# A change to a kernel

A Trainium2 kernel in raw Bass. Each change is traced through the code before it is run; then its result is given, and at the end why.

## The inputs

The reference program's inputs, by name, type and shape:

~~~text
x: float32 [32, 32, 512]
ctx_768: float32 [32, 257, 384]
mask_BxS_bk0: bool [32, 32]
L0_xattn_Wq: float32 [512, 512]
L0_xattn_Wkv: float32 [1024, 384]
L0_attn_Wq: float32 [512, 1024]
L0_attn_bq: float32 [1024]
L0_attn_Wk: float32 [512, 1024]
L0_attn_bk: float32 [1024]
L0_attn_Wv: float32 [512, 1024]
L0_attn_bv: float32 [1024]
L0_attn_Wb: float32 [512, 16]
L0_attn_bb: float32 [16]
L0_attn_Wfd: float32 [512, 16]
L0_attn_bfd: float32 [16]
L0_attn_fast_decay_bias: float32 [16]
L0_attn_Wsd: float32 [512, 16]
L0_attn_bsd: float32 [16]
L0_attn_slow_decay_bias: float32 [16]
L0_attn_Wfg: float32 [512, 16]
L0_attn_bfg: float32 [16]
L0_attn_Wsg: float32 [512, 16]
L0_attn_bsg: float32 [16]
L0_attn_Wg: float32 [512, 1024]
L0_attn_bg: float32 [1024]
L0_attn_onorm_w: float32 [64]
L0_attn_Wo: float32 [1024, 512]
L0_attn_bo: float32 [512]
L0_attn_resonance_flux: float32 []
L0_ffn_router_w: float32 [512, 8]
L0_ffn_gate_proj: float32 [8, 512, 1408]
L0_ffn_up_proj: float32 [8, 512, 1408]
L0_ffn_down_proj: float32 [8, 1408, 512]
~~~

## The kernel

This version passes the check below. Parts that the changes do not touch are left out, as marked.

~~~python
from contextlib import ExitStack, contextmanager
import concourse.bass as bass
from concourse import mybir
F32 = mybir.dt.float32
F32R = mybir.dt.float32r
U8 = mybir.dt.uint8
I32 = mybir.dt.int32
ALU = mybir.AluOpType
ACT = mybir.ActivationFunctionType
AX = mybir.AxisListType
P = 128
B, N, C = 32, 32, 512
TOK = B * N
NT = TOK // P
BT = P // N
KC = C // P
M, CY = 257, 384
KY = CY // P
HX, DX = 16, 32
HG = P // DX
H, DK = 16, 64
HC = H * DK // P
HALF = TOK // 2
TH = HALF // P
SG = B * H // P
BS = P // H
W = 8
NZ = 10
QT = BS * N
# ... lines 30 to 32 left out
E, F = 8, 1408
FC = F // P
BLK = 256
RING = 4
NB = -(-F // BLK)
TILES = (2 * TOK + E * (P - 1)) // P
NG = 5
# ... lines 40 to 43 left out
    def sem(name):
        made.append(nc.alloc_semaphore(name))
        return made[-1]
# ... lines 47 to 49 left out
class Chain:
    def __init__(self, eng, sem):
        self.eng, self.sem, self.n, self.base = eng, sem, 0, 0
    def link(self, ins):
        self.n += 1
        ins.then_inc(self.sem, 1)
        self.eng.wait_ge(self.sem, self.base + self.n)
def layer_norm(nc, tag, x_nat, xnT, ident, psum, row_scale=None, residual_T=None, before=None, after=None, xn=None):
    with ExitStack() as ctx:
        sb = lambda name, shape: ctx.enter_context(nc.sbuf_tensor(tag + name, shape, F32))
        sem = lambda name: ctx.enter_context(nc.semaphore(tag + name))
        stats, mv = sb("stats", [P, NT, 6]), sb("mv", [P, NT, 2])
        var, std, rs = sb("var", [P, NT]), sb("std", [P, NT]), sb("rs", [P, NT])
        xn = xn if xn is not None else sb("xn", [P, NT, C])
        own, added, res_ready, var_ready, std_ready = sem("own"), sem("added"), sem("res"), sem("varr"), sem("stdr")
        xn_ready, tr_done, copied = sem("xnr"), sem("tr"), sem("cp")
        b = before or {}
        with nc.Block() as block:
            @block.sync
            def _(sp):
                if "sync" in b:
                    b["sync"](sp)
            @block.gpsimd
            def _(pool):
                if "gpsimd" in b:
                    b["gpsimd"](pool)
            @block.vector
            def _(dve):
# ... lines 78 to 95 left out
                for t in range(NT):
                    nc.vector.tensor_scalar(xn[:, t, :], x_nat[:, t, :], mv[:, t, 0:1], rs[:, t:t + 1],
                                            ALU.subtract, ALU.mult).then_inc(xn_ready, 1)
            @block.scalar
            def _(act):
                act.wait_ge(var_ready, 1)
                nc.scalar.activation(std[:, :], var[:, :], ACT.Sqrt).then_inc(std_ready, 1)
                for t in range(NT):
                    act.wait_ge(tr_done, t + 1)
                    nc.scalar.copy(xnT[:, :, t * P:(t + 1) * P],
                                   psum[t % 2].rearrange("p (k n) -> p k n", k=KC)).then_inc(copied, 1)
            @block.tensor
            def _(pe):
                if "tensor" in b:
                    b["tensor"](pe)
                if residual_T is not None:
                    for t in range(NT):
                        if t >= 2:
                            pe.wait_ge(added, t - 1)
                        for k in range(KC):
                            mm = pe.transpose(psum[2 + t % 2][:, k * P:(k + 1) * P],
                                              residual_T[:, k, t * P:(t + 1) * P], ident[:, :])
                        mm.then_inc(res_ready, 1)
                for t in range(NT):
                    pe.wait_ge(xn_ready, t + 1)
                    if t >= 2:
                        pe.wait_ge(copied, t - 1)
                    for k in range(KC):
                        mm = pe.transpose(psum[t % 2][:, k * P:(k + 1) * P], xn[:, t, k * P:(k + 1) * P], ident[:, :])
                    mm.then_inc(tr_done, 1)
                if after is not None:
                    pe.wait_ge(copied, NT)
                    after(pe)
def cross_attention(nc, d, ps, ident, x_nat, xnT, mask_scale):
    with ExitStack() as ctx:
        sb = lambda name, shape: ctx.enter_context(nc.sbuf_tensor(name, shape, F32))
        sem = lambda name: ctx.enter_context(nc.semaphore(name))
        wq = sb("xa_wq", [P, KC, C])
        wkv = sb("xa_wkv", [P, KY, 2 * C])
        ctx_last = sb("ctx_last", [P, KY, B])
        v_last = sb("v_last", [B, C])
# ... lines 137 to 154 stand in the diff
            pool.wait_ge(consts, 1)
            nc.gpsimd.affine_select(out=ident[:, :], in_=ident[:, :], compare_op=ALU.not_equal, fill=1.0, base=0,
                                    pattern=[[-1, P]], channel_multiplier=1).then_inc(consts, 1)
            nc.gpsimd.memset(block_mask[:, :, :], 0.0).then_inc(consts, 1)
            pool.wait_ge(consts, 3)
            for h in range(HG):
                nc.gpsimd.memset(block_mask[h * DX:(h + 1) * DX, h, :], 1.0).then_inc(consts, 1)
        def mask_rows(dve, ch):
# ... lines 163 to 182 stand in the diff
                        pe.wait_ge(q_copied, i - 3)
                    for k in range(KC):
# ... lines 185 to 277 stand in the diff
                        mm.then_inc(t_done, 1)
                def apply(b, s, tail, r4):
                    pe.wait_ge(t_copied, (b + 1) * 3)
# ... lines 281 to 325 stand in the diff
                    if not (isinstance(b, int) and b < 2):
                        dve.wait_ge(s_done, (b - 1) * KC)
                    q = qT[:, :, bass.ds(b * N, N)]
                    nc.vector.tensor_tensor(q_blocks[s][:, :, :, :], q[:, :, None, :].to_broadcast([P, KC, HG, N]),
                                            block_mask[:, None, :, :].to_broadcast([P, KC, HG, N]),
                                            ALU.mult).then_inc(qb_done, 1)
                def maxima(b, s):
                    for c in range(KC):
                        dve.wait_ge(s_done, b * KC + c + 1)
                        nc.vector.tensor_reduce(neg_max[s][:, c:c + 1], ps[c][:, 0:M], AX.X, ALU.max,
                                                negate=True).then_inc(max_done, 1)
                def normalize(b, s):
                    dve.wait_ge(exp_done, (b + 1) * KC)
                    nc.vector.reciprocal(total[s][:, :], total[s][:, :]).then_inc(recip_done, 1)
                    dve.wait_ge(recip_done, b + 1)
# ... lines 341 to 350 stand in the diff
                                            block_mask[:, None, :, :].to_broadcast([P, KC, HG, N]),
                                            ALU.mult).then_inc(masked_done, 1)
                    dve.wait_ge(masked_done, b + 1)
# ... lines 354 to 371 stand in the diff
    with ExitStack() as ctx:
        sb = lambda name, shape: ctx.enter_context(nc.sbuf_tensor(name, shape, F32))
        sem = lambda name: ctx.enter_context(nc.semaphore(name))
        w = [sb(f"pw{n}", [P, KC, H * DK]) for n in "kqv"]
        bias = sb("p_bias", [P, 3, HC])
        w_gates = sb("w_gates", [P, KC, NG * H])
        g_bias, g_bias2 = sb("g_bias", [NG * H, 1]), sb("g_bias2", [NG * H, 1])
        head_cols = sb("head_cols", [P, HC, H])
        kqT = sb("kqT", [P, HC, 2, QT])
        vT = sb("vT", [P, HC, QT])
        q_sq = [sb(f"q_sq{s}", [P, QT]) for s in range(2)]
        gates, qq = sb("gates", [NG * H, QT]), sb("qq", [H, QT])
        gram = [sb(f"gram{s}", [P, HC, 2, 3, N]) for s in range(2)]
        v_row = [sb(f"v_row{s}", [P, H * DK]) for s in range(2)]
        bk, prod = sb("r_bk", [P, N, N]), sb("r_solve", [P, 2 * N * N // 4])
        rkq, inv = sb("r_rkq", [P, 2, N]), sb("r_inv", [P, 2, N])
        bk2, rho, kap, tmp = sb("r_bk2", [P, N]), sb("r_rho", [P, N]), sb("r_kap", [P, N]), sb("r_tmp", [P, N])
        cf, mix = sb("r_cf", [P, N, NZ]), sb("r_mix", [P, 3, NZ])
        half_low = sb("r_half_low", [P, W, W])
        w_in = [sem(f"pw_in{n}") for n in "kqvg"]
        zeroed, consts, bias_done = sem("g_zeroed"), sem("p_consts"), sem("g_bias_done")
        pj_done, pj_used, sq_done, qq_mm, qq_used = sem("pj_done"), sem("pj_used"), sem("sq_done"), sem("qq_mm"), sem("qq_used")
# ... lines 394 to 399 left out
        PJ_BANK = [0, 1, 7]
        SPLIT = 22
        def bc(ap, shape):
            return ap.to_broadcast([P] + shape)
        with nc.Block() as block:
            @block.sync
            def _(sp):
                sp.dma_start(w[0][:, :, :], d["Wk"].rearrange("(k p) n -> p k n", p=P)).then_inc(w_in[0], 16)
                for n, name in enumerate(("bk", "bq", "bv")):
                    sp.dma_start(bias[:, n, :], d[name]).then_inc(w_in[0], 16)
                sp.dma_start(w[1][:, :, :], d["Wq"].rearrange("(k p) n -> p k n", p=P)).then_inc(w_in[1], 16)
                for g, name in enumerate(("b", "fd", "sd", "fg", "sg")):
                    sp.dma_start(w_gates[:, :, g * H:(g + 1) * H],
                                 d["W" + name].rearrange("(k p) h -> p k h", p=P)).then_inc(w_in[3], 16)
                    sp.dma_start(g_bias[g * H:(g + 1) * H, :], d["b" + name]).then_inc(w_in[3], 16)
                sp.wait_ge(zeroed, 1)
                sp.dma_start(g_bias2[H:2 * H, :], d["fast_decay_bias"]).then_inc(w_in[3], 16)
                sp.dma_start(g_bias2[2 * H:3 * H, :], d["slow_decay_bias"]).then_inc(w_in[3], 16)
                sp.dma_start(w[2][:, :, :], d["Wv"].rearrange("(k p) n -> p k n", p=P)).then_inc(w_in[2], 16)
                sp.dma_start(rf[:, :], d["rf"].to_broadcast([P, 1])).then_inc(rf_in, 16)
                for q in range(SG):
# ... lines 421 to 428 left out
                    cols = slice(q * QT, (q + 1) * QT)
                    sp.wait_ge(pj_used, (q + 1) * JOBS)
                    sp.wait_ge(qq_used, q + 1)
                    sp.dma_start(d["gates"][0:NG * H, cols], gates[:, :]).then_inc(gates_out, 16)
                    sp.dma_start(d["gates"][NG * H:(NG + 1) * H, cols], qq[:, :]).then_inc(gates_out, 16)
# ... lines 434 to 436 left out
                    for i in range(BS):
                        b = q * BS + i
                        rows = slice(i * H, (i + 1) * H)
                        sp.dma_start(G[rows, q, :, :, :].rearrange("h i e n -> h i (e n)"),
                                     d["gram"][b * N:(b + 1) * N, :].rearrange("i (h e) -> h i e", h=H)).then_inc(loaded[q], 16)
                        sp.dma_start(gt[rows, q, :, :],
# ... lines 443 to 446 left out
            def _(pool):
                nc.gpsimd.memset(g_bias2[:, :], 0.0).then_inc(zeroed, 1)
                nc.gpsimd.memset(head_cols[:, :, :], 0.0).then_inc(consts, 1)
                pool.wait_ge(consts, 1)
                for c in range(HC):
                    for a in range(2):
                        nc.gpsimd.memset(head_cols[a * DK:(a + 1) * DK, c, 2 * c + a:2 * c + a + 1], 1.0).then_inc(consts, 1)
                pool.wait_ge(consts, 1 + 2 * HC)
                nc.gpsimd.memset(half_low[:, :, :], 0.0).then_inc(masked, 1)
                pool.wait_ge(masked, 1)
                for x in range(W):
                    if x:
                        nc.gpsimd.memset(half_low[:, x, 0:x], 1.0).then_inc(masked, 1)
                    nc.gpsimd.memset(half_low[:, x, x:x + 1], 0.5).then_inc(masked, 1)
# ... lines 461 to 463 left out
            def _(pe):
                def sum_squares(q, c):
                    if q == 0 and c == 0:
                        pe.wait_ge(consts, 1 + 2 * HC)
# ... lines 468 to 472 left out
                for q in range(SG):
                    cols = slice(q * QT, (q + 1) * QT)
                    n = q * JOBS
                    for part in (0, 1, 3, 2):
                        if q == 0:
                            pe.wait_ge(w_in[part], [64, 16, 16, 16 * (2 * NG + 2)][part])
                        for c in range(HC if part < 3 else 1):
                            if n >= 3:
                                pe.wait_ge(pj_used, n - 2)
                            for k in range(KC):
                                if part < 3:
                                    mm = pe.matmul(ps[PJ_BANK[n % 3]][:, 0:QT], w[part][:, k, c * P:(c + 1) * P], xnT[:, k, cols],
                                                   start=(k == 0), stop=(k == KC - 1))
                                else:
                                    mm = pe.matmul(ps[PJ_BANK[n % 3]][0:NG * H, 0:QT], w_gates[:, k, :], xnT[:, k, cols],
                                                   start=(k == 0), stop=(k == KC - 1))
                            mm.then_inc(pj_done, 1)
# ... lines 490 to 496 left out
                    for t in (2 * q, 2 * q + 1):
                        tc = tile_cols(t)
                        for j in range(PAIRS):
# ... lines 500 to 503 left out
                            bank = [ps[2 + 2 * (m % 2)], ps[3 + 2 * (m % 2)]]
                            if j < 4:
                                for i in range(2):
                                    for a in range(2):
                                        rows = slice(a * DK, (a + 1) * DK)
                                        mm = pe.matmul(bank[a][:, i * 2 * P:(i + 1) * 2 * P], kqT[rows, 2 * j + i, 0, tc],
                                                       kqT[rows, 2 * j + i, :, tc], start=True, stop=True)
                            elif j < 6:
                                for i in range(4):
                                    for a in range(2):
                                        rows, c = slice(a * DK, (a + 1) * DK), (j - 4) * 4 + i
                                        mm = pe.matmul(bank[a][:, i * P:(i + 1) * P], vT[rows, c, tc], vT[rows, c, tc],
                                                       start=True, stop=True)
                            else:
                                for c in range(HC):
                                    mm = pe.transpose(bank[c // 4][:, (c % 4) * P:(c % 4 + 1) * P], vT[:, c, tc], ident[:, :])
                            mm.then_inc(pair_done, 1)
            def take_pair(eng, copy, a, t, j):
                m = t * PAIRS + j
                eng.wait_ge(pair_done, m + 1)
                bank = ps[2 + 2 * (m % 2) + a]
                used = pair_dve if a == 0 else pair_act
                if j == 0 and t >= 2:
                    eng.wait_ge(gram_out[t % 2], 16 * (t // 2))
                if j == 6:
                    if t >= 2:
                        eng.wait_ge(v_out[t % 2], 16 * (t // 2))
                    copy(v_row[t % 2][:, a * 512:(a + 1) * 512], bank).then_inc(used, 1)
                    return
                for b in range(BT):
                    rows = slice(b * N, (b + 1) * N)
                    if j < 4:
                        dst = gram[t % 2][rows, 2 * j:2 * j + 2, a, 0:2, :]
                        src = bank.rearrange("p (i e b n) -> p i e b n", i=2, e=2, b=BT)[rows, :, :, b, :]
                    else:
                        dst = gram[t % 2][rows, (j - 4) * 4:(j - 3) * 4, a, 2, :]
                        src = bank.rearrange("p (i b n) -> p i b n", i=4, b=BT)[rows, :, b, :]
                    ins = copy(dst, src)
                ins.then_inc(used, 1)
            @block.scalar
            def _(act):
# ... lines 545 to 547 left out
                for q in range(SG):
# ... lines 549 to 551 left out
                    for part in (0, 1, 3, 2):
                        if part == 3 and q:
                            roots(q - 1)
                        for c in range(HC if part < 3 else 1):
# ... lines 556 to 562 left out
                            else:
                                dst = vT[:, c, :] if part == 2 else kqT[:, c, part, :]
                                nc.scalar.activation(dst, ps[PJ_BANK[n % 3]][:, 0:QT], ACT.Silu,
# ... lines 566 to 572 left out
                    for t in (2 * q, 2 * q + 1):
                        for j in range(PAIRS):
                            take_pair(act, nc.scalar.copy, 1, t, j)
                roots(SG - 1)
            @block.vector
            def _(dve):
# ... lines 579 to 607 left out
                def prepare(g):
# ... lines 609 to 618 left out
                    link(tt(tmp[:, :], beta, kap[:, :], ALU.subtract))
# ... lines 620 to 635 left out
                def solve(g, steps):
                    for i in steps:
                        parts, at = [], 0
                        for e, lo in ((1, i), (0, i + 1)):
                            size = i * (N - lo)
                            if size:
                                parts.append((e, lo, prod[:, at:at + size].rearrange("p (j t) -> p j t", j=i)))
                            at += size
                        for e, lo, part in parts:
                            ins = tt(part, bc(bk[:, i, 0:i][:, :, None], [i, N - lo]), bc(G[:, g, i, e, lo:N][:, None, :], [i, N - lo]), ALU.mult)
                        link(ins)
                        for e, lo, part in parts:
                            ins = tt(G[:, g, 0:i, e, lo:N], G[:, g, 0:i, e, lo:N], part, ALU.subtract)
                        link(ins)
                first, rest = range(N - 1, SPLIT, -1), range(SPLIT, 0, -1)
                dve.wait_ge(w_in[3], 16 * (2 * NG + 2))
                tt(g_bias[:, :], g_bias[:, :], g_bias2[:, :], ALU.add).then_inc(bias_done, 1)
                mixing()
                for q in range(SG):
# ... lines 655 to 658 left out
                    if q:
                        prepare(q - 1)
                        solve(q - 1, first)
# ... lines 662 to 672 left out
def recurrence(nc, d, ps, xnT, G, gt, phi, wz, rf, gate):
    with ExitStack() as ctx:
        sb = lambda name, shape: ctx.enter_context(nc.sbuf_tensor(name, shape, F32))
        sem = lambda name: ctx.enter_context(nc.semaphore(name))
# ... lines 677 to 679 left out
        blank = outw[:, 0, 0:C // N, :].rearrange("p j t -> p (j t)")
# ... lines 681 to 696 left out
        with nc.Block() as block:
            @block.sync
            def _(sp):
                sp.dma_start(wg[:, :, :], d["Wg"].rearrange("(k p) n -> p k n", p=P)).then_inc(g_in, 16)
                for c in range(HC):
                    sp.dma_start(bg[:, c, :], d["bg"].rearrange("p c -> c p")[c:c + 1, :],
                                 allow_slow_non_contiguous=True).then_inc(g_in, 16)
                sp.wait_ge(zeroed, 4)
                sp.dma_start(d["x_slots"].rearrange("(s p) c -> p s c", p=P),
                             blank[:, None, :].to_broadcast([P, TILES, C])).then_inc(blank_out, 16)
                sp.wait_ge(blank_out, 16)
                sp.wait_ge(out_done, N * POOL_STEPS)
                for s in range(SG):
                    sp.dma_start(d["outw"][s * P:(s + 1) * P, :], outw[:, s, :, :].rearrange("p j t -> p (j t)")).then_inc(stored, 16)
                sp.wait_ge(stored, 16 * SG)
            @block.gpsimd
            def _(pool):
                nc.gpsimd.memset(z[:, 0:NZ - 1, :], 0.0).then_inc(zeroed, 1)
                nc.gpsimd.memset(z[:, NZ - 1:NZ, :], 1.0).then_inc(zeroed, 1)
                nc.gpsimd.memset(ones[:, :], 1.0).then_inc(zeroed, 1)
                nc.gpsimd.memset(outw[:, :, :, :], 0.0).then_inc(zeroed, 1)
                pool.wait_ge(zeroed, 4)
                pool.wait_ge(blank_out, 16)
                for t in range(N):
                    u, m, n = t % PSI, t + 1, t * POOL_STEPS
                    pool.wait_ge(psi_ready, t + 1)
                    nc.gpsimd.tensor_tensor(cg[:, :, :], cap[u][:, :, :], gt[:, :, 3:5, t].rearrange("p s e -> p e s"),
                                            ALU.mult).then_inc(out_done, 1)
                    pool.wait_ge(out_done, n + 1)
                    nc.gpsimd.tensor_tensor(outs[:, :, :, 0:m], psi[u][:, :, :, 0:m], bc(cg[:, :, :, None], [2, SG, m]),
                                            ALU.mult).then_inc(out_done, 1)
                    pool.wait_ge(out_done, n + 2)
                    nc.gpsimd.tensor_tensor(outsum[:, :, 0:m], outs[:, 0, :, 0:m], outs[:, 1, :, 0:m], ALU.add).then_inc(out_done, 1)
                    pool.wait_ge(out_done, n + 3)
                    nc.gpsimd.tensor_tensor(outw[:, :, 0:m, t], outsum[:, :, 0:m], G[:, :, 0:m, 1, t], ALU.mult).then_inc(out_done, 1)
            @block.tensor
            def _(pe):
                pe.wait_ge(g_in, 16 * (HC + 1))
                pe.wait_ge(zeroed, 3)
                for n in range(2 * NT):
                    t, hf = n // 2, n % 2
                    if n >= 8:
                        pe.wait_ge(g_used, n - 7)
                    for k in range(KC):
                        pe.matmul(ps[n % 8], xnT[:, k, t * P:(t + 1) * P], wg[:, k, hf * 512:(hf + 1) * 512], start=(k == 0), stop=False)
                    pe.matmul(ps[n % 8], ones[:, :], bg[:, hf * 4:(hf + 1) * 4, :].rearrange("o c p -> o (c p)"),
                              start=False, stop=True).then_inc(g_done, 1)
            @block.scalar
            def _(act):
                for t in range(N):
                    act.wait_ge(nm_ready, t + 1)
                    nc.scalar.activation(root[:, :, :], nm[:, :, :], ACT.Sqrt).then_inc(root_ready, 1)
                    n = t - LATE
                    if 0 <= n < 2 * NT:
                        act.wait_ge(g_done, n + 1)
                        nc.scalar.copy(gate[:, n // 2, (n % 2) * 8:(n % 2 + 1) * 8, :].rearrange("p h k -> p (h k)"), ps[n % 8]).then_inc(g_used, 1)
                act.wait_ge(g_used, 2 * NT)
                for t in range(NT):
                    rows = gate[:, t, :, :].rearrange("p h k -> p (h k)")
                    nc.scalar.activation(rows, rows, ACT.Silu)
            @block.vector
            def _(dve):
# ... lines 759 to 763 left out
                for t in range(N):
                    u, m = t % PSI, t + 1
                    if t:
                        link(tt(pr[:, :, :, 0:t], phi[:, :, :, 0:t], bc(G[:, None, :, 0:t, 0, t], [2, SG, t]), ALU.mult))
                        rows = [(x, min(x + W, m), min(x + W, t)) for x in range(0, m, W)]
                        parts, at = [], 0
# ... lines 770 to 804 left out
def outputs(nc, d, ps, ident, x_nat, gate):
    with ExitStack() as ctx:
        sb = lambda name, shape: ctx.enter_context(nc.sbuf_tensor(name, shape, F32))
        sem = lambda name: ctx.enter_context(nc.semaphore(name))
# ... lines 809 to 812 left out
        oT = [sb(f"o_gT{s}", [P, HC, P]) for s in range(2)]
        ss, rms, inv = sb("o_ss", [P, H]), sb("o_rms", [P, H]), [sb(f"o_inv{s}", [P, H]) for s in range(2)]
        w_in, t_in = sem("ow_in"), [sem(f"ot_in{s}") for s in range(2)]
        consts, blocks_zero, x_bias = sem("o_consts"), sem("blocks_zero"), sem("x_bias")
# ... lines 817 to 820 left out
        O_BANK, T_BANK, Y_BANK = 0, 4, 6
        with nc.Block() as block:
            @block.sync
            def _(sp):
                sp.wait_ge(blocks_zero, 2)
                for t in range(NT):
                    s = t % 2
                    if t >= 2:
                        sp.wait_ge(o_done, t - 1)
                    for i in range(BT):
                        b = t * BT + i
                        sp.dma_start(outw[s][i * N:(i + 1) * N, :, i * N:(i + 1) * N],
                                     d["outw"][b * H:(b + 1) * H, :].rearrange("h (j t) -> j h t", j=N)).then_inc(t_in[s], 16)
                    sp.dma_start(v_row[s][:, :, :].rearrange("p h k -> p (h k)"), d["v_rows"][t * P:(t + 1) * P, :]).then_inc(t_in[s], 16)
                    if t == 0:
                        sp.dma_start(wo[:, :, :], d["Wo"].rearrange("(c p) n -> p c n", p=P)).then_inc(w_in, 16)
                        for a in range(2):
                            sp.dma_start(w_norm[a * DK:(a + 1) * DK, :], d["onorm_w"]).then_inc(w_in, 16)
                        sp.dma_start(bo[:, :], d["bo"].to_broadcast([P, C])).then_inc(w_in, 16)
            @block.gpsimd
            def _(pool):
                nc.gpsimd.memset(eps[:, :], EPS).then_inc(consts, 1)
                for s in range(2):
                    nc.gpsimd.memset(outw[s][:, :, :], 0.0).then_inc(blocks_zero, 1)
            @block.tensor
            def _(pe):
                def mix(t):
# ... lines 848 to 852 left out
                    for h in range(H):
                        mm = pe.matmul(ps[O_BANK + 2 * s + h // 8][:, (h % 8) * DK:(h % 8 + 1) * DK], outw[s][:, h, :],
                                       v_row[s][:, h, :], start=True, stop=True)
                    mm.then_inc(o_done, 1)
                def project_out(t):
# ... lines 858 to 861 left out
                    for c in range(HC):
                        mm = pe.transpose(ps[T_BANK + c // 4][:, (c % 4) * P:(c % 4 + 1) * P],
# ... lines 864 to 870 left out
                    for c in range(HC):
                        if c % 4 == 0:
                            pe.wait_ge(oT_done, 2 * t + c // 4 + 1)
                        mm = pe.matmul(ps[Y_BANK + s], oT[s][:, c, :], wo[:, c, :], start=(c == 0), stop=(c == HC - 1))
# ... lines 875 to 939 left out
def delta_rule(nc, d, ps, ident, x_nat, xnT):
    with nc.sbuf_tensor("r_gram", [P, SG, N, 3, N], F32) as G, nc.sbuf_tensor("r_gates", [P, SG, NG + 1, N], F32) as gt, \
            nc.sbuf_tensor("r_phi", [P, 2, SG, N], F32) as phi, nc.sbuf_tensor("r_wz", [P, SG, N, 3, NZ], F32) as wz, \
            nc.sbuf_tensor("r_rf", [P, 1], F32) as rf:
        project(nc, d, ps, ident, xnT, G, gt, phi, wz, rf)
        with nc.sbuf_tensor("o_gate", [P, NT, H, DK], F32) as gate:
# ... lines 946 to 950 left out
def route(nc, d, ps, xnT, xn3, weight, slot, slot_w, tile_expert):
    with ExitStack() as ctx:
        sb = lambda name, shape: ctx.enter_context(nc.sbuf_tensor(name, shape, F32))
        sem = lambda name: ctx.enter_context(nc.semaphore(name))
# ... lines 955 to 958 left out
        s, best, at_best, first = sb("s", [P, NT, E]), sb("best", [P, NT]), sb("at_best", [P, NT, E]), sb("first", [P, NT])
# ... lines 960 to 965 left out
        slot_f, seen, which = sb("slot_f", [P, 2, NT]), sb("seen", [P, TILES, E - 1]), sb("which", [P, TILES])
        changed = sb("changed", [P, TILES])
        w_in, consts, scored, own, shifted, exp_done = sem("rt_in"), sem("rt_consts"), sem("scored"), sem("rt_own"), sem("shifted"), sem("rt_exp")
# ... lines 969 to 973 left out
            def _(sp):
                sp.dma_start(router[:, :, :], d["router_w"].rearrange("(k p) e -> p k e", p=P)).then_inc(w_in, 16)
# ... lines 976 to 999 left out
            def _(pe):
                pe.wait_ge(w_in, 16)
                for t in range(NT):
                    for k in range(KC):
                        mm = pe.matmul(ps[0][:, t * E:(t + 1) * E], xnT[:, k, t * P:(t + 1) * P], router[:, k, :],
                                       start=(k == 0), stop=(k == KC - 1))
                mm.then_inc(scored, 1)
                pe.wait_ge(counted, 1)
                pe.matmul(ps[1][:, 0:NT * E], before_m[:, :], chosen[:, :, :].rearrange("p t e -> p (t e)"), start=True, stop=False)
                pe.matmul(ps[1][:, 0:NT * E], ones_m[:, :], earlier[:, :, :].rearrange("p t e -> p (t e)"), start=False, stop=True)
                pe.matmul(ps[2][:, 0:E], ones_m[:, :], count[:, :], start=True, stop=True).then_inc(ranked, 1)
            @block.scalar
            def _(act):
                act.wait_ge(shifted, 1)
                nc.scalar.activation(e[:, :, :], e[:, :, :], ACT.Exp).then_inc(exp_done, 1)
# ... lines 1015 to 1064 left out
def experts(nc, d, ps, ident, x_nat, slot, slot_w, tile_expert, out):
    with ExitStack() as ctx:
        sb = lambda name, shape, dt=F32: ctx.enter_context(nc.sbuf_tensor(name, shape, dt))
        sem = lambda name: ctx.enter_context(nc.semaphore(name))
# ... lines 1069 to 1084 left out
        GU_BANK, H_BANK, X_BANK, Y_BANK = 0, 3, 5, 6
# ... lines 1086 to 1223 left out
            def _(pool):
                pool.wait_ge(gl_done, STEPS)
                pool.wait_ge(y_out[0], 16 * ((TILES + 1) // 2))
                pool.wait_ge(y_out[1], 16 * (TILES // 2))
                for t in range(NT):
                    for r in range(2):
                        nc.gpsimd.indirect_dma_start(
                            out=yg[r][t][:, :], out_offset=None, in_=d["y_slots"],
                            in_offset=bass.IndirectOffsetOnAxis(ap=slot[:, r * NT + t:r * NT + t + 1], axis=0)).then_inc(y_in[t], 16)
# ... lines 1233 to 1269 left out
def perceiver_layer(nc, d, out):
    with ExitStack() as ctx:
        sb = lambda name, shape, dt=F32: ctx.enter_context(nc.sbuf_tensor(name, shape, dt))
        ps = [ctx.enter_context(nc.psum_tensor(f"bank{i}", [P, 512], F32))[:, :] for i in range(8)]
        ident = sb("ident", [P, P])
# ... lines 1275 to 1277 left out
        slot = sb("slot", [P, 2 * NT], I32)
        slot_w = sb("slot_w", [P, 2, NT])
        tile_expert = sb("tile_expert", [P, 2, TILES], I32)
        with nc.sbuf_tensor("xnT", [P, KC, TOK], F32) as xnT:
            cross_attention(nc, d, ps, ident, x_nat, xnT, mask_scale)
            delta_rule(nc, d, ps, ident, x_nat, xnT)
            with nc.sbuf_tensor("xn3", [P, NT, C], F32) as xn3:
# ... lines 1285 to 1314 left out
    for name, shape in SCRATCH.items():
# ... lines 1316 to 1320 left out
~~~

## The check

Each version is built for the chip and then run in the instruction-level simulator with its race detector on. The run must end, and the outputs must be finite and agree with the reference within bounds. A version can fail by a data race, a semaphore race, a deadlock, NaN or inf, wrong values, a read of memory that it has not written, or a refusal by the build. The simulator fills memory that was never written with NaN and refuses most reads of bytes that still belong to an earlier tile.

## Change 1, to the kernel above

~~~diff
--- before.py
+++ after.py
@@ -137,18 +137,26 @@
         block_mask = sb("block_mask", [P, HG, N])
         qT = sb("qT", [P, KC, TOK])
         oT = sb("oT", [P, KC, TOK])
+        k_last = sb("k_last", [P, KC, B])
+        raw = sb("ctx_raw", [P, 2, KY, M])
+        sbr = lambda name, shape: ctx.enter_context(nc.sbuf_tensor(name, shape, F32R))
+        wkv_hi, wkv_lo = sbr("xa_wkv_hi", [P, KY, 2 * C]), sbr("xa_wkv_lo", [P, KY, 2 * C])
+        ctx_hi, ctx_lo = ([sbr(f"ctx_{n}{s}", [P, KY, 2, M - 1]) for s in range(2)] for n in ("hi", "lo"))
         mask_u8 = ctx.enter_context(nc.sbuf_tensor("mask_u8", [P, NT], U8))
         x_in, w_in, consts, vl_done, vl_copied, vl_out = (sem("x_in"), sem("xw_in"), sem("consts"), sem("vl_done"),
                                                           sem("vl_copied"), sem("vl_out"))
+        wq_in, ctx_in, hi_done, lo_done, wkv_split = sem("xq_in"), sem("ctx_in"), sem("ctx_hi_done"), sem("ctx_lo_done"), sem("wkv_split")
+        def load_context(sp, j):
+            for a in range(2):
+                sp.dma_start(raw[:, a, :, :], d["ctxT"][2 * j + a:2 * j + a + 1, :, :].rearrange("a (k p) m -> p (a k) m", p=P)
+                             ).then_inc(ctx_in, 16)
         def load(sp):
             sp.dma_start(x_nat[:, :, :], d["x"].rearrange("(t p) c -> p t c", p=P)).then_inc(x_in, 16)
             sp.dma_start(mask_u8[:, :], d["mask"]).then_inc(x_in, 16)
+            sp.dma_start(wq[:, :, :], d["wqT"].rearrange("(k p) n -> p k n", p=P)).then_inc(wq_in, 16)
             sp.dma_start(wkv[:, :, :], d["wkvT"].rearrange("(k p) n -> p k n", p=P)).then_inc(w_in, 16)
             sp.dma_start(ctx_last[:, :, :], d["ctx_last"].rearrange("(k p) n -> p k n", p=P)).then_inc(w_in, 16)
-            sp.dma_start(wq[:, :, :], d["wqT"].rearrange("(k p) n -> p k n", p=P)).then_inc(w_in, 16)
-            sp.wait_ge(w_in, 48)
-            sp.wait_ge(vl_copied, 1)
-            sp.dma_start(d["v_last"], v_last[:, :]).then_inc(vl_out, 16)
+            load_context(sp, 0)
         def constants(pool):
             ones = nc.gpsimd.memset(ident[:, :], 0.0)
             ones.then_inc(consts, 1)
@@ -163,20 +171,31 @@
             dve.wait_ge(x_in, 32)
             ch.link(nc.vector.tensor_copy(mask_scale[:, :], mask_u8[:, :]))
             ch.link(nc.vector.tensor_scalar(mask_scale[:, :], mask_scale[:, :], DX ** -0.5, None, ALU.mult))
-            dve.wait_ge(vl_done, 1)
-            nc.vector.tensor_copy(v_last[:, :], ps[7][0:B, :]).then_inc(vl_copied, 1)
-        def last_values(pe):
-            pe.wait_ge(w_in, 48)
-            pe.wait_ge(consts, 2)
-            for k in range(KY):
-                mm = pe.matmul(ps[7][0:B, :], ctx_last[:, k, :], wkv[:, k, C:2 * C], start=(k == 0), stop=(k == KY - 1))
-            mm.then_inc(vl_done, 1)
         layer_norm(nc, "n1_", x_nat, xnT, ident, ps, row_scale=mask_scale[:, :],
-                   before={"sync": load, "gpsimd": constants, "vector": mask_rows, "tensor": last_values})
+                   before={"sync": load, "gpsimd": constants, "vector": mask_rows,
+                           "tensor": lambda pe: pe.wait_ge(consts, 2)})
+        def split_hi(act, s):
+            nc.scalar.copy(ctx_hi[s][:, :, :, :], raw[:, :, :, 0:M - 1].rearrange("p a k m -> p k a m")).then_inc(hi_done, 1)
+        def split_lo(s):
+            nc.vector.tensor_tensor(ctx_lo[s][:, :, :, :], raw[:, :, :, 0:M - 1].rearrange("p a k m -> p k a m"),
+                                    ctx_hi[s][:, :, :, :].bitcast(F32), ALU.subtract).then_inc(lo_done, 1)
         q_done, q_copied = sem("q_done"), sem("q_copied")
         with nc.Block() as block:
+            @block.sync
+            def _(sp):
+                sp.wait_ge(vl_copied, 1)
+                sp.dma_start(d["v_last"], v_last[:, :]).then_inc(vl_out, 16)
+            @block.scalar
+            def _(act):
+                act.wait_ge(w_in, 32)
+                nc.scalar.copy(wkv_hi[:, :, :], wkv[:, :, :]).then_inc(wkv_split, 1)
+                act.wait_ge(ctx_in, 32)
+                split_hi(act, 0)
+                act.wait_ge(vl_done, 2)
+                nc.scalar.copy(k_last[:, :, :].rearrange("p c b -> p (c b)"), ps[6][:, 0:KC * B]).then_inc(vl_copied, 1)
             @block.tensor
             def _(pe):
+                pe.wait_ge(wq_in, 16)
                 for i in range(2 * KC):
                     c, hf = i % KC, i // KC
                     if i >= 4:
@@ -185,93 +204,109 @@
                         mm = pe.matmul(ps[i % 4], wq[:, k, c * P:(c + 1) * P], xnT[:, k, hf * HALF:(hf + 1) * HALF],
                                        start=(k == 0), stop=(k == KC - 1))
                     mm.then_inc(q_done, 1)
+                pe.wait_ge(w_in, 32)
+                for k in range(KY):
+                    mm = pe.matmul(ps[7][0:B, :], ctx_last[:, k, :], wkv[:, k, C:2 * C], start=(k == 0), stop=(k == KY - 1))
+                mm.then_inc(vl_done, 1)
+                for c in range(KC):
+                    for k in range(KY):
+                        mm = pe.matmul(ps[6][:, c * B:(c + 1) * B], wkv[:, k, c * P:(c + 1) * P], ctx_last[:, k, :],
+                                       start=(k == 0), stop=(k == KY - 1))
+                mm.then_inc(vl_done, 1)
             @block.vector
             def _(dve):
                 for i in range(2 * KC):
                     c, hf = i % KC, i // KC
                     dve.wait_ge(q_done, i + 1)
                     nc.vector.tensor_copy(qT[:, c, hf * HALF:(hf + 1) * HALF], ps[i % 4]).then_inc(q_copied, 1)
-        attend(nc, d, ps, ident, wkv, block_mask, qT, oT, vl_out)
+                    if i == KC:
+                        dve.wait_ge(wkv_split, 1)
+                        nc.vector.tensor_tensor(wkv_lo[:, :, :], wkv[:, :, :], wkv_hi[:, :, :].bitcast(F32), ALU.subtract).then_inc(wkv_split, 1)
+                        dve.wait_ge(hi_done, 1)
+                        split_lo(0)
+                dve.wait_ge(vl_done, 1)
+                nc.vector.tensor_copy(v_last[:, :], ps[7][0:B, :]).then_inc(vl_copied, 1)
+        attend(nc, d, ps, ident, wkv_hi, wkv_lo, k_last, ctx_hi, ctx_lo, block_mask, qT, oT, vl_out,
+               load_context, split_hi, split_lo, ctx_in, hi_done, lo_done)
         layer_norm(nc, "n2_", x_nat, xnT, ident, ps, residual_T=oT)
-def attend(nc, d, ps, ident, wkv, block_mask, qT, oT, vl_out):
+def attend(nc, d, ps, ident, wkv_hi, wkv_lo, k_last, ctx_hi, ctx_lo, block_mask, qT, oT, vl_out,
+           load_context, split_hi, split_lo, ctx_in, hi_done, lo_done):
     with ExitStack() as ctx:
         sb = lambda name, shape: ctx.enter_context(nc.sbuf_tensor(name, shape, F32))
         sem = ctx.enter_context(cleared_semaphores(nc))
-        ctxT = [sb(f"ctxT{s}", [P, KY, M]) for s in range(2)]
-        kT = [sb(f"xkT{s}", [P, KC, M]) for s in range(2)]
+        kT = sb("xkT", [P, 2, KC, M])
         val = [sb(f"xv{s}", [P, 2, C]) for s in range(2)]
-        v_tail = [sb(f"v_tail{s}", [1, C]) for s in range(4)]
+        v_tail = [sb(f"v_tail{s}", [KC, P]) for s in range(4)]
         q_blocks = [sb(f"q_blocks{s}", [P, KC, HG, N]) for s in range(2)]
         prob = [sb(f"prob{s}", [P, KC, M]) for s in range(2)]
         probT = [sb(f"probT{s}", [P, 2, C]) for s in range(2)]
-        probT_tail = [sb(f"probT_tail{s}", [1, C]) for s in range(2)]
+        probT_tail = [sb(f"probT_tail{s}", [KC, KC, P]) for s in range(2)]
         neg_max = [sb(f"neg_max{s}", [P, KC]) for s in range(2)]
         total = [sb(f"total{s}", [P, KC]) for s in range(2)]
         o_masked = sb("o_masked", [P, KC, HG, N])
-        ctx_in, tail_in = [sem(f"ctx_in{s}") for s in range(2)], [sem(f"tail_in{s}") for s in range(4)]
+        tail_in = [sem(f"tail_in{s}") for s in range(4)]
         k_done, k_copied, v_done, v_copied = sem("k_done"), sem("k_copied"), sem("v_done"), sem("v_copied")
         s_done, max_done, exp_done, norm_done = sem("s_done"), sem("max_done"), sem("exp_done"), sem("norm_done")
         t_done, t_copied, o_done, o_taken, qb_done = sem("t_done"), sem("t_copied"), sem("o_done"), sem("o_taken"), sem("qb_done")
         recip_done, masked_done = sem("recip_done"), sem("masked_done")
-        def batches(eng, step):
-            step(0, 0, 0)
-            with eng.Fori(0, B // 2 - 1) as i:
-                step(i * 2 + 1, 1, i)
-                step(i * 2 + 2, 0, i + 1)
-            step(B - 1, 1, B // 2 - 1)
         first = lambda b: isinstance(b, int) and b == 0
         with nc.Block() as block:
             @block.sync
             def _(sp):
-                def load_context(b):
-                    if b >= 2:
-                        sp.wait_ge(k_done, (b - 1) * KC)
-                        sp.wait_ge(v_done, (b - 1) * 2)
-                    sp.dma_start(ctxT[b % 2][:, :, :], d["ctxT"][b:b + 1, :, :].rearrange("a (k p) m -> p (a k) m", p=P)
-                                 ).then_inc(ctx_in[b % 2], 16)
                 def load_tail(b):
                     if b >= 4:
                         sp.wait_ge(o_done, b - 3)
-                    sp.dma_start(v_tail[b % 4][:, :], d["v_last"][b:b + 1, :]).then_inc(tail_in[b % 4], 16)
-                load_context(0)
-                load_context(1)
+                    sp.dma_start(v_tail[b % 4][:, :], d["v_last"][b:b + 1, :].rearrange("a (c n) -> (a c) n", c=KC)
+                                 ).then_inc(tail_in[b % 4], 16)
                 sp.wait_ge(vl_out, 16)
-                load_tail(0)
-                load_tail(1)
-                for b in range(2, B):
-                    load_context(b)
-                    load_tail(b)
+                for j in range(B // 2):
+                    if j:
+                        sp.wait_ge(lo_done, j)
+                        load_context(sp, j)
+                    load_tail(2 * j)
+                    load_tail(2 * j + 1)
             @block.tensor
             def _(pe):
-                def keys_values(b, s, r):
-                    pe.wait_ge(ctx_in[s], (r + 1) * 16)
+                def three(bank, parts, others):
+                    hi, lo = parts
+                    other_hi, other_lo = others
+                    for k in range(KY):
+                        pe.matmul(bank, hi(k), other_hi(k), start=(k == 0), stop=False)
+                        pe.matmul(bank, hi(k), other_lo(k), start=False, stop=False)
+                        mm = pe.matmul(bank, lo(k), other_hi(k), start=False, stop=(k == KY - 1))
+                    return mm
+                def keys(j, s):
+                    pe.wait_ge(lo_done, j + 1)
                     for c in range(KC):
-                        if not first(b):
-                            pe.wait_ge(exp_done, (b - 1) * KC + c + 1)
-                        for k in range(KY):
-                            mm = pe.matmul(ps[c][:, 0:M], wkv[:, k, c * P:(c + 1) * P], ctxT[s][:, k, :],
-                                           start=(k == 0), stop=(k == KY - 1))
-                        mm.then_inc(k_done, 1)
+                        if not first(j):
+                            pe.wait_ge(exp_done, (j * 2 - 1) * KC + c + 1)
+                        three(ps[c],
+                              [lambda k, w=w: w[:, k, c * P:(c + 1) * P] for w in (wkv_hi, wkv_lo)],
+                              [lambda k, x=x: x[s][:, k, :, :].rearrange("p a m -> p (a m)") for x in (ctx_hi, ctx_lo)]
+                              ).then_inc(k_done, 1)
+                def values(b, j, s):
+                    pe.wait_ge(lo_done, j + 1)
                     if not (isinstance(b, int) and b < 2):
                         pe.wait_ge(t_copied, (b - 1) * 3)
                     for m in range(2):
-                        for k in range(KY):
-                            mm = pe.matmul(ps[4 + m], ctxT[s][:, k, m * P:(m + 1) * P], wkv[:, k, C:2 * C],
-                                           start=(k == 0), stop=(k == KY - 1))
-                        mm.then_inc(v_done, 1)
-                def scores(b, s):
+                        three(ps[4 + m],
+                              [lambda k, x=x: x[s[0]][:, k, s[1], m * P:(m + 1) * P] for x in (ctx_hi, ctx_lo)],
+                              [lambda k, w=w: w[:, k, C:2 * C] for w in (wkv_hi, wkv_lo)]).then_inc(v_done, 1)
+                def scores(b, s, j):
                     pe.wait_ge(qb_done, b + 1)
                     for c in range(KC):
-                        pe.wait_ge(k_copied, b * KC + c + 1)
-                        pe.matmul(ps[c][:, 0:M], q_blocks[s][:, c, :, :].rearrange("p h n -> p (h n)"), kT[s][:, c, :],
+                        pe.wait_ge(k_copied, j * (KC + 1) + c + 2)
+                        pe.matmul(ps[c][:, 0:M], q_blocks[s][:, c, :, :].rearrange("p h n -> p (h n)"), kT[:, s, c, :],
                                   start=True, stop=True).then_inc(s_done, 1)
                 def turn(b, s, values_ahead):
                     pe.wait_ge(norm_done, b + 1)
                     for m in range(3):
                         if m > 0 and values_ahead:
                             pe.wait_ge(v_copied, (b + 1) * 2 + m)
-                        rows = P if m < 2 else 1
-                        bank = [6, 4, 5][m]
+                        if m == 2:
+                            pe.transpose(ps[5][0:KC, 0:P], prob[s][:, :, M - 1], ident[:, :]).then_inc(t_done, 1)
+                            break
+                        rows, bank = P, [6, 4][m]
                         for c in range(KC):
                             mm = pe.transpose(ps[bank][0:rows, c * P:(c + 1) * P], prob[s][:, c, m * P:m * P + rows],
                                               ident[:, :])
@@ -281,45 +316,73 @@
                     pe.wait_ge(tail_in[tail], (r4 + 1) * 16)
                     if not first(b):
                         pe.wait_ge(o_taken, b)
+                    pe.matmul(ps[7], v_tail[tail][:, :], probT_tail[s][:, :, :].rearrange("e c n -> e (c n)"), start=True, stop=False)
                     for c in range(KC):
                         cols = slice(c * P, (c + 1) * P)
                         for m in range(2):
-                            pe.matmul(ps[7][:, cols], val[s][:, m, cols], probT[s][:, m, cols], start=(m == 0), stop=False)
-                        mm = pe.matmul(ps[7][:, cols], v_tail[tail][:, cols], probT_tail[s][:, cols], start=False, stop=True)
+                            mm = pe.matmul(ps[7][:, cols], val[s][:, m, cols], probT[s][:, m, cols], start=False,
+                                           stop=(c == KC - 1 and m == 1))
                     mm.then_inc(o_done, 1)
-                def ahead(b, s, r, tail, r4):
-                    keys_values(b + 1, 1 - s, r)
-                    turn(b, s, True)
-                    scores(b + 1, 1 - s)
-                    apply(b, s, tail, r4)
-                keys_values(0, 0, 0)
-                scores(0, 0)
-                ahead(0, 0, 0, 0, 0)
-                ahead(1, 1, 1, 1, 0)
-                ahead(2, 0, 1, 2, 0)
+                def first_ahead(b, j, slot, tail, r4):
+                    values(b + 1, j, (slot, 1))
+                    turn(b, 0, True)
+                    scores(b + 1, 1, j)
+                    apply(b, 0, tail, r4)
+                def second_ahead(b, j, slot, tail, r4):
+                    values(b + 1, j + 1, (1 - slot, 0))
+                    keys(j + 1, 1 - slot)
+                    turn(b, 1, True)
+                    scores(b + 1, 0, j + 1)
+                    apply(b, 1, tail, r4)
+                values(0, 0, (0, 0))
+                keys(0, 0)
+                scores(0, 0, 0)
+                first_ahead(0, 0, 0, 0, 0)
+                second_ahead(1, 0, 0, 1, 0)
                 with pe.Fori(0, B // 4 - 1) as i:
-                    ahead(i * 4 + 3, 1, i * 2 + 2, 3, i)
-                    ahead(i * 4 + 4, 0, i * 2 + 2, 0, i + 1)
-                    ahead(i * 4 + 5, 1, i * 2 + 3, 1, i + 1)
-                    ahead(i * 4 + 6, 0, i * 2 + 3, 2, i + 1)
+                    first_ahead(i * 4 + 2, i * 2 + 1, 1, 2, i)
+                    second_ahead(i * 4 + 3, i * 2 + 1, 1, 3, i)
+                    first_ahead(i * 4 + 4, i * 2 + 2, 0, 0, i + 1)
+                    second_ahead(i * 4 + 5, i * 2 + 2, 0, 1, i + 1)
+                first_ahead(B - 2, B // 2 - 1, 1, 2, B // 4 - 1)
                 turn(B - 1, 1, False)
                 apply(B - 1, 1, 3, B // 4 - 1)
             @block.scalar
             def _(act):
-                def step(b, s, r):
-                    for c in range(KC):
-                        act.wait_ge(k_done, b * KC + c + 1)
-                        nc.scalar.copy(kT[s][:, c, :], ps[c][:, 0:M]).then_inc(k_copied, 1)
+                def take_values(b, s):
                     if not (isinstance(b, int) and b < 2):
                         act.wait_ge(o_done, b - 1)
                     for m in range(2):
                         act.wait_ge(v_done, b * 2 + m + 1)
                         nc.scalar.copy(val[s][:, m, :], ps[4 + m]).then_inc(v_copied, 1)
+                def take_keys(j):
+                    if not first(j):
+                        act.wait_ge(s_done, j * 2 * KC)
+                    nc.scalar.copy(kT[:, :, :, M - 1], k_last[:, :, bass.ds(j * 2, 2)].rearrange("p c a -> p a c")).then_inc(k_copied, 1)
+                    for c in range(KC):
+                        act.wait_ge(k_done, j * KC + c + 1)
+                        nc.scalar.copy(kT[:, :, c, 0:M - 1], ps[c].rearrange("p (a m) -> p a m", a=2)).then_inc(k_copied, 1)
+                def exponents(b, s):
                     for c in range(KC):
                         act.wait_ge(max_done, b * KC + c + 1)
                         nc.scalar.activation(prob[s][:, c, :], ps[c][:, 0:M], ACT.Exp, bias=neg_max[s][:, c:c + 1],
                                              accum_out=total[s][:, c:c + 1]).then_inc(exp_done, 1)
-                batches(act, step)
+                def pair(j, slot, last=False):
+                    take_values(j * 2, 0)
+                    take_keys(j)
+                    exponents(j * 2, 0)
+                    if not last:
+                        act.wait_ge(ctx_in, (j + 2) * 32)
+                        if not first(j):
+                            act.wait_ge(v_done, j * 4)
+                        split_hi(act, 1 - slot)
+                    take_values(j * 2 + 1, 1)
+                    exponents(j * 2 + 1, 1)
+                pair(0, 0)
+                with act.Fori(0, B // 4 - 1) as i:
+                    pair(i * 2 + 1, 1)
+                    pair(i * 2 + 2, 0)
+                pair(B // 2 - 1, 1, last=True)
             @block.vector
             def _(dve):
                 def spread_queries(b, s):
@@ -341,10 +404,12 @@
                     nc.vector.tensor_tensor(prob[s][:, :, :], prob[s][:, :, :],
                                             total[s][:, :, None].to_broadcast([P, KC, M]), ALU.mult).then_inc(norm_done, 1)
                 def take_turned(b, s):
-                    for m in range(3):
+                    for m in range(2):
                         dve.wait_ge(t_done, b * 3 + m + 1)
-                        dst = probT[s][:, m, :] if m < 2 else probT_tail[s][:, :]
-                        nc.vector.tensor_copy(dst, ps[[6, 4, 5][m]][0:P if m < 2 else 1, :]).then_inc(t_copied, 1)
+                        nc.vector.tensor_copy(probT[s][:, m, :], ps[[6, 4][m]]).then_inc(t_copied, 1)
+                    dve.wait_ge(t_done, b * 3 + 3)
+                    nc.vector.tensor_tensor(probT_tail[s][:, :, :], ps[5][0:KC, 0:P][:, None, :].to_broadcast([KC, KC, P]),
+                                            ident[0:KC, 0:KC][:, :, None].to_broadcast([KC, KC, P]), ALU.mult).then_inc(t_copied, 1)
                 def take_out(b, s):
                     dve.wait_ge(o_done, b + 1)
                     nc.vector.tensor_tensor(o_masked[:, :, :, :], ps[7].rearrange("p (c h n) -> p c h n", c=KC, h=HG),
@@ -354,18 +419,27 @@
                     nc.vector.tensor_reduce(oT[:, :, bass.ds(b * N, N)], o_masked[:, :, :, :].rearrange("p c h n -> p c n h"),
                                             AX.X, ALU.add).then_inc(o_taken, 1)
                 def ahead(b, s):
-                    spread_queries(b + 1, 1 - s)
                     take_turned(b, s)
                     maxima(b + 1, 1 - s)
                     take_out(b, s)
                     normalize(b + 1, 1 - s)
+                def pair_ahead(j, slot, last=False):
+                    spread_queries(j * 2 + 1, 1)
+                    if not last:
+                        dve.wait_ge(hi_done, j + 2)
+                        split_lo(1 - slot)
+                    ahead(j * 2, 0)
+                    if not last:
+                        spread_queries(j * 2 + 2, 0)
+                        ahead(j * 2 + 1, 1)
                 spread_queries(0, 0)
                 maxima(0, 0)
                 normalize(0, 0)
-                ahead(0, 0)
-                with dve.Fori(0, B // 2 - 1) as i:
-                    ahead(i * 2 + 1, 1)
-                    ahead(i * 2 + 2, 0)
+                pair_ahead(0, 0)
+                with dve.Fori(0, B // 4 - 1) as i:
+                    pair_ahead(i * 2 + 1, 1)
+                    pair_ahead(i * 2 + 2, 0)
+                pair_ahead(B // 2 - 1, 1, last=True)
                 take_turned(B - 1, 1)
                 take_out(B - 1, 1)
 def project(nc, d, ps, ident, xnT, G, gt, phi, wz, rf):
~~~

### Trace

1. Hunks in order.
- Buffers: adds k_last, raw, wkv_hi/lo, ctx_hi/lo (F32R), and semaphores wq_in, ctx_in, hi_done, lo_done, wkv_split. The v_last store leaves `load`.
- The v_last matmul leaves `last_values` and moves into the query block, with new sync and scalar bodies, bank 6 for last keys and bank 7 for last values.
- attend: paired kT, v_tail [4,128], probT_tail [4,4,128]; context loads move to pairs.
- PE: `three`, keys per pair, values per batch, new tail matmul into bank 7.
- Scalar: take_values, take_keys, exponents, split_hi. Vector: split_lo, new tail product, pair loops.

2. Space, per partition. cross_attention: wq 8192, wkv 12288, qT and oT 32768, raw 6168, wkv_hi/lo 24576, four ctx parts 24576, small ones about 3.5 KB: about 112 KB. x_nat, xnT and ident add about 33 KB. attend adds kT 8224, val 8192, v_tail 2048, q_blocks 4096, prob 8224, probT 8192, probT_tail 4096, o_masked 2048: about 45 KB. The total is near 191,000 bytes against about 212,992, as the SBUF page of the Trainium skill gives the usable size. It fits.

3. Is raw safe between loads? Load 0 brings ctx_in to 32, and scalar waits `ctx_in, 32`. Load j waits `lo_done, j`, which is split_lo of pair j-1, itself after `hi_done`. Both readers are finished. Trip j=1: wait lo_done 1, ctx_in reaches 64, and pair(0) waits (0+2)*32 = 64. Last, j=15: ctx_in is 512, and pair(14) waits 512. The two DMAs sharing ctx_in are awaited together only, so no partial count is used.

4. Is ctx_hi/ctx_lo overwritten while PE reads? pair(j) writes slot 1-slot, last used by pair j-1. It waits `v_done, j * 4`, which covers batches up to 2j-1. keys(j-1) precedes values(2j-1) on PE, and matmuls complete in program order by the skill's TensorE page. split_lo follows through hi_done j+2. For j=0 slot 1 is fresh. Closed by the v_done wait.

5. Split operands: raw permuted is [P,3,2,256] and ctx_hi[s] is [P,3,2,256]. The subtract reads hi through `.bitcast(F32)` and writes F32R. In `three`, both operands of every matmul are F32R. Keys output is 128x512, one bank; values output is 128x512, one bank. hi*hi + hi*lo + lo*hi leaves out only lo*lo, which is small. No printed line makes these illegal.

6. Query block, semaphore by semaphore. wq_in 16 guards wq. w_in 32 covers wkv and ctx_last. wkv_split: scalar makes it 1, DVE waits 1 before its own increment to 2, so those are ordered. vl_done has only PE as source: 1 after bank 7, 2 after bank 6.

7. vl_copied now has two sources. Scalar: `nc.scalar.copy(k_last..., ps[6]...).then_inc(vl_copied, 1)`. DVE: `nc.vector.tensor_copy(v_last[:, :], ps[7][0:B, :]).then_inc(vl_copied, 1)`. The sync body has `sp.wait_ge(vl_copied, 1)` and then `sp.dma_start(d["v_last"], v_last[:, :])`. Does anything order the two increments? Scalar waits `vl_done, 2`, a PE event. DVE waits `vl_done, 1` after its eight qT copies and two subtracts. Neither waits for the other. So a value of 1 can mean that k_last is copied while v_last is still unwritten.

8. Can scalar really be first? PE's job i=7 needs only q_copied 4, so PE can run through both last-row groups while DVE still works on wkv_lo, split_lo or qT copies 5 to 7. Scalar then copies 128 elements and increments. With typical times, PE needs about 0.6 µs for bank 6's group plus a short scalar copy, against about 0.66 µs for the 512-element DVE read of bank 7. The orders are close, and DVE probably wins; values may then come out right. The engines are unsynchronised, though, so the wait at 1 can be met by either increment. Nothing else guards the store: the Block's end comes after the sync body has already issued the DMA.

9. Continue with attend. PE scores wait `j * (KC + 1) + c + 2`: j=0 c=0 waits 2 (tail column plus chunk 0); j=15 c=3 waits 80, and 16*5 = 80. kT overwrite waits s_done 8j: all scores of earlier pairs. keys(j) bank c waits exp_done (2j-1)*4+c+1, for j=1 5..8, which is batch 1. Counts agree.

10. Tail: transpose of prob[s][:, :, 256] gives [4,128] in bank 5, after `v_copied, (b+1)*2+2`. DVE multiplies by the 4x4 identity broadcast, giving a block diagonal. The matmul with K=4 covers all 512 columns with start=True, so the later start=False matmuls add onto set bits. `o_taken, b` guards bank 7. t_done still counts 3 per batch and t_copied 3 per batch.

11. Deadlock check. PE second_ahead(1) waits lo_done 2; DVE pair_ahead(0) waits hi_done 2; scalar pair(0) waits ctx_in 64, whose load waits lo_done 1, already met, and also vl_out. Act's take_values(1) follows the split and needs v_done 4, which first_ahead(0) issues before turn. Middle: pair(1) take_values(2) needs o_done 1 from apply(0), and its split needs v_done 4. Sync's tails wait o_done 2j-3 and 2j-2, which precede the need for context j+1. Last: PE's first_ahead(30), turn(31), apply(31) pair with pair(15, last). No cycle appears. Slot parity in the loops, 1 then 0, matches j odd then even.

12. Weighing: the pair pipeline holds on paper. The fault is in the query block, before attend: one wait on vl_copied at 1 with two unordered increments on two engines. The race detector should report this as a semaphore race. The dependent data race on v_last, or a read of it unwritten, is the consequence, and depends more on timing. The forecast is a semaphore race, with a data race as the next likeliest label.

Verdict before the run: it fails with a semaphore race (chance of passing: 4 in 100).

### Result

The version failed with a semaphore race.

~~~text
SemaphoreRace: Activation (I-208) increments semaphore 104:vl_copied from 1 to 2 and is not ordered after SP (I-200)'s wait for it >= 1, which can be met by DVE (I-287) (incremented it to 1) and also by this update: on hardware the wait may pass after either.
~~~

## Trying a fix

Step 7 found this. In the message, DVE (I-287), the `v_last` copy, takes `vl_copied` from 0 to 1; Activation (I-208), the `k_last` copy, takes it to 2, unordered after SP (I-200)'s wait. Counting both increments orders the store after both copies.

~~~diff
--- before.py
+++ after.py
@@ -184,5 +184,5 @@
             @block.sync
             def _(sp):
-                sp.wait_ge(vl_copied, 1)
+                sp.wait_ge(vl_copied, 2)
                 sp.dma_start(d["v_last"], v_last[:, :]).then_inc(vl_out, 16)
             @block.scalar
~~~

At 2 the wait needs both copies, so neither increment can stand in for the other and `v_last` is complete before its store. Both copies wait only for PE, scalar and DVE work that never waits for this store, so no cycle arises. The later `vl_out` wait keeps its count of 16. The remaining risk is a hidden fault in `attend`, chiefly the new start and stop flags on bank 7 or the numerical bounds; the recounted waits agree. Chance of passing: 86 in 100.

The patched version passed the check.

The run confirms that with `sp.wait_ge(vl_copied, 2)` the race is gone and nothing else fails; the patched version was not run on a chip. The patch cures the fault but adds more order than needed: the `v_last` store now also waits for the `k_last` copy, an overlap given up. A semaphore of its own for that copy would avoid this. The forecast's "wait only for PE, scalar and DVE work" is false: Activation also waits for the loads counted by `w_in` and `ctx_in`.

## Why change 1 failed

The message rests on this rule: an increment that a wait did not count, but that can help to meet it, must be ordered after the wait, or after the increments that the wait counted. Here the second increment of `vl_copied` was ordered after neither. Before the change, the DVE copy of `v_last` made the only printed increment, so a count of 1 meant that the buffer was written.

A chip is exposed too. The overview page of the Trainium skill says that engines run in parallel and are ordered only through semaphores. If Activation comes first, SP can store `v_last` before DVE has written it. That order was not run.

The trace in hindsight. The forecast was right. Step 7 decided it, by listing both increments against SP's wait for 1; step 8 followed this to the early store. Step 8's times do not fix the order: "about 0.6 µs" for PE has no measurement behind it, and "about 0.66 µs" for DVE is the read of bank 7 alone, without whatever DVE still has queued before the copy. The message shows DVE incrementing first in the simulated run, which does not fix the order on a chip. The patched version settles, for the simulator, the doubts closed in steps 2 to 6 and 9 to 11: space, F32R operands, slot reuse, counts and deadlock. It leaves those lines as they are.

To carry over. When a change adds an increment to a semaphore that is already waited on, check whether the new increment can help to meet the existing wait. Unless it is ordered after that wait, or after the increments that the wait was meant to count, the wait no longer proves that their work is done.
